# Expert FFN restructured to compute gate and up projections already transposed, removing the per-tile transposes of the hidden activations

A Trainium2 kernel in raw Bass, reviewed for correctness before it was run.

## The reference

~~~python
import numpy as np
import jax
import jax.numpy as jnp
def _softmax(x, axis=-1):
    return jax.nn.softmax(x, axis=axis)
def _gelu(x):
    return jax.nn.gelu(x, approximate=True)
def _silu(x):
    return jax.nn.silu(x)
def _sigmoid(x):
    return jax.nn.sigmoid(x)
def _layernorm(x, axis=-1, eps=1e-05):
    m = jnp.mean(x, axis=axis, keepdims=True)
    v = jnp.var(x, axis=axis, keepdims=True)
    return (x - m) / jnp.sqrt(v + eps)
def _scatter_add(tgt, idx, src, axis=0):
    return tgt.at[idx].add(src)
def _segment_sum(src, seg, n):
    return jax.ops.segment_sum(src, seg, n)
kernel_name = 'mk_xattn_ffn_d1_seqx_r4_7ac368'
def setup_inputs(seed: int=0):
    np.random.seed(seed)
    _w = jnp.asarray
    def _rec_inputs():
        import jax
        import jax.numpy as jnp
        _rk = jax.random.key(seed)
        x = -0.0002928 + 1 * jax.random.normal(jax.random.fold_in(_rk, 1), (16, 256, 256), jnp.float32)
        _lenS = 256 - jax.random.randint(jax.random.fold_in(_rk, 7), (16,), 0, max(1, 256 // 4) + 1, jnp.int32)
        _lenS2 = 256 - jax.random.randint(jax.random.fold_in(_rk, 8), (16,), 0, max(1, 256 // 4) + 1, jnp.int32)
        _ctx_1024P = jax.random.normal(jax.random.fold_in(_rk, 11), (16, 16, 256), jnp.float32)
        _ctx_1024c = jax.random.dirichlet(jax.random.fold_in(_rk, 511), 0.3 * jnp.ones((16,), jnp.float32), (16, 256))
        _ctx_1024t = jnp.einsum('bsk,bkd->bsd', _ctx_1024c, _ctx_1024P)
        _ctx_1024t = _ctx_1024t * jax.lax.rsqrt(jnp.mean(jnp.square(_ctx_1024t)) + 1e-12) * 0.953939
        ctx_1024 = -1.39393e-06 + 0.999914 * (_ctx_1024t + 0.3 * jax.random.normal(jax.random.fold_in(_rk, 611), (16, 256, 256), jnp.float32))
        _validS = jnp.arange(256)[None, :] < _lenS[:, None]
        _validS2 = jnp.arange(256)[None, :] < _lenS2[:, None]
        _causal = jnp.tril(jnp.ones((256, 256), dtype=bool))
        mask_1x1xSxS2_ik0 = jnp.where(jnp.broadcast_to(_validS2[0:1, None, None, :], (1, 1, 256, 256)), 0, 1).astype(jnp.int32)
        return (x, ctx_1024, mask_1x1xSxS2_ik0)
    x, ctx_1024, mask_1x1xSxS2_ik0 = _rec_inputs()
    def _L0_xattn_setup():
        import jax, jax.numpy as jnp
        import numpy as np
        B, T, D, H = (2, 512, 256, 16)
        DK = D // H
        key = jax.random.key(seed)
        ks = jax.random.split(key, 12)
        s = 1.0 / np.sqrt(D)
        inp = {'Q': jax.random.normal(ks[0], (B, T, D), jnp.float32), 'K': jax.random.normal(ks[1], (B, T, D), jnp.float32), 'V': jax.random.normal(ks[2], (B, T, D), jnp.float32), 'mask': jnp.tril(jnp.ones((T, T), jnp.int32))[None, None], 'Wq_w': jax.random.normal(ks[3], (D, D), jnp.float32) * s, 'Wq_b': jax.random.normal(ks[4], (D,), jnp.float32) * s, 'Wk_w': jax.random.normal(ks[5], (D, D), jnp.float32) * s, 'Wk_b': jax.random.normal(ks[6], (D,), jnp.float32) * s, 'Wv_w': jax.random.normal(ks[7], (D, D), jnp.float32) * s, 'Wv_b': jax.random.normal(ks[8], (D,), jnp.float32) * s, 'Wo_w': jax.random.normal(ks[9], (D, D), jnp.float32) * s, 'Wo_b': jax.random.normal(ks[10], (D,), jnp.float32) * s}
        return inp
    _L0_xattn_all = _L0_xattn_setup()
    _L0_xattn_in = {k: v for k, v in _L0_xattn_all.items() if k in ('Wq_w', 'Wq_b', 'Wk_w', 'Wk_b', 'Wv_w', 'Wv_b', 'Wo_w', 'Wo_b')}
    del _L0_xattn_all
    def _L0_ffn_setup():
        import jax, jax.numpy as jnp
        import numpy as np
        HIDDEN_SIZE = 256
        NUM_EXPERTS = 8
        MOE_INTERMEDIATE_SIZE = 352
        NUM_EXPERTS_PER_TOK = 2
        SHARED_EXPERT_INTERMEDIATE_SIZE = 704
        B, T = (2, 256)
        W_SCALE = 0.02
        key = jax.random.key(seed)
        ks = jax.random.split(key, 8)
        H, E, I, SI = (HIDDEN_SIZE, NUM_EXPERTS, MOE_INTERMEDIATE_SIZE, SHARED_EXPERT_INTERMEDIATE_SIZE)
        return {'x': jax.random.normal(ks[0], (B, T, H), jnp.float32), 'gate_w': jax.random.normal(ks[1], (E, H), jnp.float32) * W_SCALE, 'experts_gate_up': jax.random.normal(ks[2], (E, 2 * I, H), jnp.float32) * W_SCALE, 'experts_down': jax.random.normal(ks[3], (E, H, I), jnp.float32) * W_SCALE, 'shared_gate_w': jax.random.normal(ks[4], (SI, H), jnp.float32) * W_SCALE, 'shared_up_w': jax.random.normal(ks[5], (SI, H), jnp.float32) * W_SCALE, 'shared_down_w': jax.random.normal(ks[6], (H, SI), jnp.float32) * W_SCALE, 'shared_expert_gate_w': jax.random.normal(ks[7], (1, H), jnp.float32) * W_SCALE}
    _L0_ffn_all = _L0_ffn_setup()
    _L0_ffn_in = {k: v for k, v in _L0_ffn_all.items() if k in ('gate_w', 'experts_gate_up', 'experts_down', 'shared_gate_w', 'shared_up_w', 'shared_down_w', 'shared_expert_gate_w')}
    del _L0_ffn_all
    return {'x': x, 'ctx_1024': ctx_1024, 'mask_1x1xSxS2_ik0': mask_1x1xSxS2_ik0, 'L0_xattn_Wq_w': _L0_xattn_in['Wq_w'], 'L0_xattn_Wq_b': _L0_xattn_in['Wq_b'], 'L0_xattn_Wk_w': _L0_xattn_in['Wk_w'], 'L0_xattn_Wk_b': _L0_xattn_in['Wk_b'], 'L0_xattn_Wv_w': _L0_xattn_in['Wv_w'], 'L0_xattn_Wv_b': _L0_xattn_in['Wv_b'], 'L0_xattn_Wo_w': _L0_xattn_in['Wo_w'], 'L0_xattn_Wo_b': _L0_xattn_in['Wo_b'], 'L0_ffn_gate_w': _L0_ffn_in['gate_w'], 'L0_ffn_experts_gate_up': _L0_ffn_in['experts_gate_up'], 'L0_ffn_experts_down': _L0_ffn_in['experts_down'], 'L0_ffn_shared_gate_w': _L0_ffn_in['shared_gate_w'], 'L0_ffn_shared_up_w': _L0_ffn_in['shared_up_w'], 'L0_ffn_shared_down_w': _L0_ffn_in['shared_down_w'], 'L0_ffn_shared_expert_gate_w': _L0_ffn_in['shared_expert_gate_w']}
def reference(x, ctx_1024, mask_1x1xSxS2_ik0, L0_xattn_Wq_w, L0_xattn_Wq_b, L0_xattn_Wk_w, L0_xattn_Wk_b, L0_xattn_Wv_w, L0_xattn_Wv_b, L0_xattn_Wo_w, L0_xattn_Wo_b, L0_ffn_gate_w, L0_ffn_experts_gate_up, L0_ffn_experts_down, L0_ffn_shared_gate_w, L0_ffn_shared_up_w, L0_ffn_shared_down_w, L0_ffn_shared_expert_gate_w):
    import jax
    import jax.numpy as jnp
    def _L0_xattn_ref(Q, K, V, mask, Wq_w, Wq_b, Wk_w, Wk_b, Wv_w, Wv_b, Wo_w, Wo_b):
        import jax, jax.numpy as jnp
        import numpy as np
        B, T, D, H = (2, 512, 256, 16)
        DK = D // H
        b, tq, c = Q.shape
        tk = K.shape[1]
        q = (Q @ Wq_w + Wq_b).reshape(b, tq, H, DK).transpose(0, 2, 1, 3)
        k = (K @ Wk_w + Wk_b).reshape(b, tk, H, DK).transpose(0, 2, 1, 3)
        v = (V @ Wv_w + Wv_b).reshape(b, tk, H, DK).transpose(0, 2, 1, 3)
        scores = jnp.einsum('bhqd,bhkd->bhqk', q, k) / jnp.sqrt(jnp.float32(DK))
        scores = jnp.where(mask == 0, jnp.float32(-1000000000.0), scores)
        attn = jax.nn.softmax(scores, axis=-1)
        out = jnp.einsum('bhqk,bhkd->bhqd', attn, v)
        out = out.transpose(0, 2, 1, 3).reshape(b, tq, c)
        return out @ Wo_w + Wo_b
    def _L0_ffn_ref(x, gate_w, experts_gate_up, experts_down, shared_gate_w, shared_up_w, shared_down_w, shared_expert_gate_w):
        import jax, jax.numpy as jnp
        import numpy as np
        HIDDEN_SIZE = 256
        NUM_EXPERTS = 8
        MOE_INTERMEDIATE_SIZE = 352
        NUM_EXPERTS_PER_TOK = 2
        SHARED_EXPERT_INTERMEDIATE_SIZE = 704
        B, T = (2, 256)
        W_SCALE = 0.02
        Bx, Tx, H = x.shape
        E = gate_w.shape[0]
        I = experts_down.shape[2]
        x_flat = x.reshape(Bx * Tx, H)
        logits = x_flat @ gate_w.T
        scores = jax.nn.softmax(logits, axis=-1)
        _, topk_ids = jax.lax.top_k(scores, NUM_EXPERTS_PER_TOK)
        in_topk = jax.nn.one_hot(topk_ids, E, dtype=x.dtype).sum(axis=1)
        w = scores * in_topk
        gu = jnp.einsum('nh,eih->nei', x_flat, experts_gate_up)
        g, u = (gu[..., :I], gu[..., I:])
        h = jax.nn.silu(g) * u
        expert_out = jnp.einsum('nei,ehi->neh', h, experts_down)
        out = jnp.einsum('neh,ne->nh', expert_out, w)
        shared = jax.nn.silu(x_flat @ shared_gate_w.T) * (x_flat @ shared_up_w.T) @ shared_down_w.T
        shared_weight = jax.nn.sigmoid(x_flat @ shared_expert_gate_w.T)
        out = out + shared_weight * shared
        return out.reshape(Bx, Tx, H)
    x = x + _L0_xattn_ref(_layernorm(x, axis=-1), ctx_1024, ctx_1024, mask_1x1xSxS2_ik0, L0_xattn_Wq_w, L0_xattn_Wq_b, L0_xattn_Wk_w, L0_xattn_Wk_b, L0_xattn_Wv_w, L0_xattn_Wv_b, L0_xattn_Wo_w, L0_xattn_Wo_b)
    x = x + _L0_ffn_ref(_layernorm(x, axis=-1), L0_ffn_gate_w, L0_ffn_experts_gate_up, L0_ffn_experts_down, L0_ffn_shared_gate_w, L0_ffn_shared_up_w, L0_ffn_shared_down_w, L0_ffn_shared_expert_gate_w)
    return x
_drawn_inputs = setup_inputs
def setup_inputs(seed=0):
    import zlib
    import numpy as np
    out = dict(_drawn_inputs(seed))
    spreads = {}
    factors = {'L0_xattn_Wq_b': 4.012,
     'L0_xattn_Wk_b': 8.0,
     'L0_ffn_gate_w': 8.0,
     'L0_ffn_experts_gate_up': 8.0,
     'L0_ffn_experts_down': 8.0,
     'L0_ffn_shared_gate_w': 4.693,
     'L0_ffn_shared_up_w': 4.608,
     'L0_ffn_shared_down_w': 4.634,
     'L0_ffn_shared_expert_gate_w': 8.0}
    for name, (base, spread) in spreads.items():
        noise = np.random.default_rng([zlib.crc32(name.encode()), seed]).standard_normal(out[name].shape)
        drawn = base * np.exp(spread * noise) if base else spread * noise
        out[name] = jnp.asarray(drawn.astype(out[name].dtype))
    for name, factor in factors.items():
        out[name] = (out[name] * factor).astype(out[name].dtype)
    return out
~~~

## The kernel before

This version passed the check below.

Parts that the change does not touch are left out, as marked.

~~~python
import concourse.bass as bass
from concourse import mybir
from contextlib import ExitStack
FP32 = mybir.dt.float32
FP16 = mybir.dt.float16
BF16 = mybir.dt.bfloat16
INT32 = mybir.dt.int32
UINT32 = mybir.dt.uint32
ALU = mybir.AluOpType
ACT = mybir.ActivationFunctionType
AX = mybir.AxisListType
P = 128
D = 256
NB = 16
SEQ = 256
TOK = NB * SEQ
NT = TOK // P
TT = SEQ // P
DC = D // P
H = 16
DK = D // H
NP = H // 2
HG = 4
NE = 8
INTER = 352
NX = NE + 2
IC = [128, 128, 96]
FW = 2 * DC * INTER + len(IC) * D
NC = len(IC)
SHARED = 2 * INTER
TAIL = SHARED - 5 * P
SUP = [(0, 2 * NC), (DC * 2 * NC * P + NC * D, 2 * NC - 1)]
SDOWN = [DC * 2 * NC * P, 2 * FW - NC * D]
UP0 = DC * INTER
DOWN0 = 2 * DC * INTER
ROWS = 48
EPS = 1e-5
MASKED = 2.0 ** 30
SCALE = DK ** -0.5
BLK = 512
NBLK = TOK // BLK
BT = BLK // P
TOPK = 2
NTILE = TOPK * TOK // P + NE - 1
REGION = TOK + P
XROWS = NE * REGION
NG = NE + 1
FILL = 6
BEFORE = 7
CHUNK = 256
STEPS = [(blk, e) for blk in range(NBLK) for e in range(2)]
SW = 2 * 2 * FW
TERMS = ((0, 0), (1, 0), (0, 1))
QUARTERS = ((0, 0), (1, 1), (0, 1), (1, 0))
# ... lines 55 to 60 left out
def block_kernel(nc, x, ctx, mask, w_in, bias_in, w_o, ffn_in, gate_in, ident_in, consts_in, tri_in, out, qk_scratch,
                 m_scratch, den_scratch, hT_dram, sw_dram, expert_rows, sorted_out):
    with ExitStack() as life:
        sb = lambda stack, n, s, t: stack.enter_context(nc.sbuf_tensor(n, s, t))
        sem = lambda n: life.enter_context(nc.semaphore(n))
# ... lines 66 to 106 left out
        moe.ps_st = [life.enter_context(nc.psum_tensor(f"ps_st{i}", [P, 4 * SEQ], FP32)) for i in range(2)]
        moe.ps_o = life.enter_context(nc.psum_tensor("ps_o", [P, HG * SEQ], FP32))
        moe.ps_m = [life.enter_context(nc.psum_tensor(f"ps_m{i}", [P, 2 * SEQ], FP32)) for i in range(2)]
# ... lines 110 to 141 left out
def attention(nc, sb, sem, xr, fwh, fwl, ident, moe, x, ctx, mask, w_in, bias_in, w_o, ffn_in, gate_in, ident_in,
# ... lines 143 to 145 left out
    with ExitStack() as here:
        t = lambda n, s, d: sb(here, n, s, d)
        WA = 3 * DC * D + HG * D
        STAGE = FW // 2
# ... lines 150 to 204 left out
        WQ, WK, WV, WO = 0, DC * D, 2 * DC * D, 3 * DC * D
# ... lines 206 to 242 left out
        ITER = NB + 5
        LATE, AWAY = 1, 2
        LAG_S, LAG_T, LAG_V = 8, 20, 21
# ... lines 246 to 256 left out
        RING = ("mt", "rt", "xt", "ct", "q", "k", "v", "ht", "o", "rk")
# ... lines 258 to 295 left out
        EXTRA, EXTRA_FROM = len(halves) - NB + 1, 5
# ... lines 297 to 330 left out
        FROM, SKIP = 8 * NB + LAG_S, (143, 149, 155)
        filler = dict(zip((g for g in range(FROM, 8 * ITER) if g not in SKIP), queue))
        LAST_T = 8 * NB - 1 + LAG_T
# ... lines 334 to 356 left out
        def _(eng):
# ... lines 358 to 364 left out
            eng.dma_start(mi[:, :, :], mask.rearrange("(t p) k -> p t k", p=P)).then_inc(s_mi, 16)
            eng.dma_start(ident[:, :], ident_in).then_inc(s_id, 16)
            eng.dma_start(aw32[:, 0:WV], w_in[:, 0:WV]).then_inc(s_aw, 16)
            load_c(0)
# ... lines 369 to 393 left out
            for i in range(ITER):
# ... lines 395 to 406 left out
                if i < NB:
                    if i + 1 < NB:
                        load_c(i + 1)
                    for what, hl, s_lo, s_w in ((0, qhl, s_ql, s_qw), (1, khl, s_kl, s_kw)):
                        eng.wait_ge(s_lo, i + 1)
                        eng.dma_start(qk_scratch[i, what, :, :, :, :].rearrange("h l r t -> r h l t"),
                                      hl[:, :, :, :]).then_inc(s_w, 16)
                    if i == 0:
                        eng.wait_ge(s_const, 8)
# ... lines 416 to 553 left out
        def _(eng):
            def shared_activation(i, u):
                piece = filled(i, u)
                if piece and piece[0] == "up":
# ... lines 558 to 566 left out
                    if k >= paired:
                        rows = slice(P - TAIL, P) if merged(n, c) else slice(0, P)
                        eng.activation(gs[k % 2][rows, :], ps_g[side(k)][0:TAIL if merged(n, c) else P, :],
                                       ACT.Silu).then_inc(moe.f_si, 1)
                    elif merged(n, c):
                        eng.wait_ge(moe.f_hl, k - 1)
                        eng.activation(gs[k % 2][P - TAIL:, :], ps_g[side(k)][0:TAIL, :], ACT.Tanh, scale=0.5)
                        eng.activation(hf[k % 2][P - TAIL:, :], ps_g[side(k)][0:TAIL, :], ACT.Copy).then_inc(moe.f_si, 1)
                    else:
                        eng.activation(gs[k % 2][:, :], ps_g[side(k)][:, :], ACT.Tanh, scale=0.5).then_inc(moe.f_si, 1)
            eng.wait_ge(s_aw, 16)
            eng.activation(awh[:, 0:WV], aw32[:, 0:WV], ACT.Copy).then_inc(s_awh, 1)
# ... lines 579 to 581 left out
            for i in range(ITER):
                for u in range(8):
# ... lines 584 to 636 left out
                    if (i, u) == (0, 2):
# ... lines 638 to 646 left out
                        eng.wait_ge(s_id, 16)
                        eng.activation(identb[:, :], ident[:, :], ACT.Copy).then_inc(s_idb, 1)
                        eng.activation(identh[:, :], ident[:, :], ACT.Copy).then_inc(s_idb, 1)
                    _, st, pv = units(i, u)
                    if st:
# ... lines 652 to 660 left out
                    if piece:
# ... lines 662 to 667 left out
                        else:
                            eng.wait_ge(s_st, 8 * (NB - 1)) if n else eng.wait_ge(s_v, NB)
                        eng.activation(f_hi[n % 2][rows, c, :], hf[k % 2][rows, :], ACT.Copy).then_inc(moe.f_hh, 1)
                    if pv and pv[1] == 7:
                        b = pv[0]
# ... lines 673 to 706 left out
        def _(eng):
# ... lines 708 to 735 left out
            def shared_low(i, u):
                piece = taken(i, u, "up")
                if piece:
# ... lines 739 to 746 left out
                    low = f_hi[n % 2][0:TAIL, c, :] if merged(n, c) else f_lo[n % 2][:, c, :]
                    eng.tensor_tensor(low, hf[k % 2][rows, :], f_hi[n % 2][rows, c, :], ALU.subtract).then_inc(moe.f_hl, 1)
                piece = taken(i, u, "down")
                if piece:
# ... lines 751 to 803 left out
            for i in range(ITER):
                for u in range(8):
# ... lines 806 to 837 left out
                    for kind, b in uses(i, u):
# ... lines 839 to 878 left out
                        elif kind in ("q", "k"):
                            s_in, hl, s_out = (s_qh, qhl, s_ql) if kind == "q" else (s_kh, khl, s_kl)
                            eng.wait_ge(s_in, b + 1)
                            eng.tensor_tensor(hl[:, :, 1, :], bank((kind, b))[:, :].rearrange("p (h t) -> p h t", h=2),
                                              hl[:, :, 0, :], ALU.subtract).then_inc(s_out, 1)
                            eng.wait_ge(s_out, b + 1)
                            eng.nop().then_inc(free((kind, b)), 1)
# ... lines 886 to 919 left out
        def _(eng):
# ... lines 921 to 944 left out
            def scores_t(b, n):
# ... lines 946 to 951 left out
                for pp in range(2):
                    for hh, c in QUARTERS:
                        rows = slice(64 * hh, 64 * hh + ROWS + 1)
                        at, first = (2 * hh + pp) * SEQ, kt * P + 64 * c
                        last = mm(ps_t[64 * c:64 * c + 64, at:at + SEQ], ks[b % 3][rows, 2 * hg + pp, first:first + 64],
                                  qs[b % 3][rows, 2 * hg + pp, :], start=False, stop=pp == 1)
                last.then_inc(s_st, 1)
            def values(b, hg):
# ... lines 960 to 967 left out
                for kt in range(TT):
                    for j in range(4):
                        last = mm(ps_o[32 * j:32 * j + DK + 1, hg * SEQ:(hg + 1) * SEQ], vx[b % 3][:, kt, 4 * hg + j, :],
                                  expo[(8 * b + 2 * hg + kt) % 4][:, 2 * (j % 2) + j // 2, :], start=kt == 0, stop=kt == TT - 1)
                last.then_inc(s_pv, 1)
            def transposes(kind, b, src):
                wait_bank(eng, (kind, b))
                o = bank((kind, b))
                for dc in range(DC):
                    for tt in range(TT):
                        at = dc * SEQ + tt * P
                        last = eng.transpose(o[:, at:at + P], src[:, tt, dc * P:(dc + 1) * P], ident[:, :])
                return last
            def project(kind, b, w0, srcT, ones, bias):
                wait_bank(eng, (kind, b))
                o = bank((kind, b))
                for hh in range(2):
                    oo = o[:, hh * SEQ:(hh + 1) * SEQ]
                    mm(oo, bhl[:, bias * D + hh * P:bias * D + (hh + 1) * P], ones, start=True, stop=False)
                    for dc in range(DC):
                        at = w0 + dc * D + hh * P
                        for wl, xl in TERMS:
                            w = (awh, awl)[wl]
                            last = mm(oo, w[:, at:at + P], srcT[xl][:, dc * SEQ:(dc + 1) * SEQ], start=False,
                                      stop=dc == DC - 1 and xl == 1)
                return last
            def shared_piece(i, u):
                piece = filled(i, u)
                if piece and piece[0] == "up":
# ... lines 997 to 1003 left out
                    prior = earlier(k)
                    for half, o, s_out in ((0, ps_g[side(k)], moe.f_gd), (1, ps_u[side(k)], moe.f_ud)):
                        if merged(n, c) and half:
                            continue
# ... lines 1008 to 1034 left out
            for i in range(ITER):
                for u in range(8):
# ... lines 1037 to 1042 left out
                    for kind, b in uses(i, u):
                        if kind == "o":
                            wait_bank(eng, (kind, b))
                            eng.wait_ge(s_onl, b + 1)
                            for tt in range(TT):
                                o = bank((kind, b))[:, tt * D:(tt + 1) * D]
                                mm(o, ones, bhl[:, 3 * D:4 * D], start=True, stop=False)
                                for hg in range(HG):
                                    for wl, xl in TERMS:
                                        w = (woh, wol)[wl]
                                        last = mm(o, (onh, onl)[xl][:, hg, tt * P:(tt + 1) * P],
                                                  w[:, hg * D:(hg + 1) * D], start=False,
                                                  stop=hg == HG - 1 and xl == 1)
                            last.then_inc(s_o, 1)
                        elif kind == "ht":
# ... lines 1058 to 1078 left out
                        elif kind == "mt":
                            wait_bank(eng, (kind, b))
                            eng.wait_ge(s_mx, 8 * b + 8)
                            for tt in range(TT):
                                last = eng.transpose(bank((kind, b))[0:H, tt * P:(tt + 1) * P], mx[b % 2][:, tt, :], ident[:, :])
                            last.then_inc(s_mt, 1)
                        elif kind == "xt":
# ... lines 1086 to 1103 left out
                        elif kind == "v":
# ... lines 1105 to 1107 left out
                            for tt in range(TT):
                                o = bank((kind, b))[:, tt * D:(tt + 1) * D]
                                mm(o, ones, bhl[:, 2 * D:3 * D], start=True, stop=False)
                                for dc in range(DC):
                                    for wl, xl in TERMS:
                                        w = (awh, awl)[wl]
                                        at = dc * SEQ + tt * P
                                        last = mm(o, cT[xl][:, at:at + P], w[:, WV + dc * D:WV + (dc + 1) * D],
                                                  start=False, stop=dc == DC - 1 and xl == 1)
                            last.then_inc(s_v, 1)
                    if (i, u) == (0, 2):
                        wait_bank(eng, "mask")
                        eng.wait_ge(s_mbf, 1)
                        for kt in range(TT):
                            for qt in range(TT):
                                at = kt * SEQ + qt * P
                                last = eng.transpose(bank("mask")[:, at:at + P], nz[:, qt, kt * P:(kt + 1) * P], ident[:, :])
                        last.then_inc(s_mbT, 1)
                        wait_bank(eng, "any")
                        for qt in range(TT):
                            last = mm(bank("any")[:, qt * P:(qt + 1) * P], anyq[:, qt:qt + 1].broadcast_to([P, P]), ident[:, :],
                                      start=True, stop=True)
                        last.then_inc(s_anyb, 1)
# ... lines 1131 to 1137 left out
def route(eng, link, moe, b, s_sel):
    rows = slice(TT * b, TT * b + TT)
    eng.wait_ge(moe.s_ex, 2 * b + 2)
    link(eng.tensor_reduce(moe.tot[:, :], moe.ex[:, :, :], axis=AX.X, op=ALU.add))
# ... lines 1142 to 1173 left out
def slots_of(eng, link, moe, b):
    rows = slice(TT * b, TT * b + TT)
    link(eng.tensor_tensor(moe.pick[:, :, :, :], moe.chosen[:, :, :, :],
                           moe.place[:, :, :].unsqueeze(1).broadcast_to([P, TOPK, TT, NE]), ALU.mult))
    link(eng.tensor_reduce(moe.slotf[:, :, :], moe.pick[:, :, :, :], axis=AX.X, op=ALU.add))
    eng.tensor_copy(moe.slot[:, :, rows], moe.slotf[:, :, :]).then_inc(moe.s_slot, 1)
def scatter(eng, moe, b, hrow, expert_rows):
    eng.wait_ge(moe.s_slot, b + 1)
    for tt in range(TT):
        for j in range(TOPK):
            n = TT * b + tt
            eng.indirect_dma_start(expert_rows, bass.IndirectOffsetOnAxis(moe.slot[:, j, n:n + 1], 0),
                                   hrow[:, tt, :], None).then_inc(moe.s_sc[b % 3], 16)
def exponentials(eng, moe, b):
# ... lines 1188 to 1196 left out
def router(eng, moe, ps, hT):
    for tt in range(TT):
        for dc in range(DC):
            for wl, xl in TERMS:
                last = eng.matmul(ps[:, 16 * tt:16 * tt + NG], hT[:, xl, dc, tt * P:(tt + 1) * P],
                                  (moe.gh, moe.gl)[wl][:, dc, :], start=dc == 0 and (wl, xl) == (0, 0),
                                  stop=dc == DC - 1 and xl == 1)
    return last
def shared_weights(eng, moe, sw_dram, i):
    cols = slice(i * CHUNK, (i + 1) * CHUNK)
    part = sum(cols.start >= end for end in (SDOWN[0], SUP[1][0], SDOWN[1]))
    eng.dma_start(moe.sw[:, :, cols], sw_dram[:, :, cols].rearrange("l p w -> p l w")).then_inc(moe.f_w[part], 16)
# ... lines 1209 to 1221 left out
def shared_up(eng, moe, n, c, half, o):
    blk, e = STEPS[n]
    first, blocks = SUP[e]
    col = (blocks // 2 + c) if half else blocks - 1 if merged(n, c) else c
    for dc in range(DC):
        at = first + (dc * blocks + col) * P
        for wl, xl in TERMS:
            last = eng.matmul(o[:, :], moe.sw[:, wl, at:at + P], moe.hT[blk % 2][:, :, xl, dc, :],
                              start=dc == 0 and (wl, xl) == (0, 0), stop=dc == DC - 1 and xl == 1)
    return last
def shared_down(eng, moe, n, j, o, hh, hl):
    e = STEPS[n][1]
    for c in range(NC):
        at = SDOWN[e] + c * D
        for wl, xl in ((0, 0), (1, 0)) if merged(n, c) else TERMS:
            last = eng.matmul(o, (hh, hl)[xl][:, c, j * P:(j + 1) * P], moe.sw[:, wl, at:at + D],
                              start=c == 0 and (wl, xl) == (0, 0),
                              stop=c == NC - 1 and (wl, xl) == ((1, 0) if merged(n, c) else (0, 1)))
    return last
def ffn(nc, sb, sem, xr, fwh, fwl, ident, moe, consts_in, hT_dram, sw_dram, expert_rows, sorted_out, out):
    identh, best, wshared, slot = moe.identh, moe.best, moe.wshared, moe.slot
    if True:
        NGB = 5
# ... lines 1245 to 1263 left out
        packed = packed.bitcast(UINT32)
        flat_expo = [e[:, :, :].rearrange("p a t -> p (a t)") for e in moe.expo]
        halfs = [e.bitcast(FP16) for e in flat_expo]
        xg = [halfs[0][:, 2 * D * i:2 * D * (i + 1)] for i in range(3)]
        xgT = [h.rearrange("p (l c t) -> p l c t", l=2, c=DC) for h in (halfs[0][:, 6 * D:8 * D], halfs[1][:, 0:2 * D])]
        ys = [flat_expo[1][:, D * (i + 1):D * (i + 2)] for i in range(3)]
        ya = [y.rearrange("p (j d) -> p j d", j=TOPK)
              for y in (flat_expo[2][:, 0:2 * D], flat_expo[2][:, 2 * D:4 * D], flat_expo[3][:, 0:2 * D],
                        flat_expo[3][:, 2 * D:4 * D], moe.vx[0][:, 0:2 * D])]
        gs, hf, hh, hl = moe.gs, moe.hf, moe.hh, moe.hl
        ps_g, ps_u, ps_d = moe.ps_g, moe.ps_u, moe.ps_d
        half_of = lambda ps: ps[:, :].bitcast(FP16)
        f_c, f_after = moe.f_c, moe.f_after
        f_pad = sem("f_pad"); f_emap = sem("f_emap")
        f_rows = sem("f_rows")
        f_gd, f_ud, f_si, f_hf, f_hh = moe.f_gd, moe.f_ud, moe.f_si, moe.f_hf, moe.f_hh
        f_hl, f_dn, f_acc = moe.f_hl, moe.f_dn, moe.f_acc
        f_out = sem("f_out")
        f_dch = sem("f_dch")
        r_x = [sem(f"r_x{i}") for i in range(3)]
        r_t = sem("r_t"); r_tx = sem("r_tx"); r_g = sem("r_g"); r_u = sem("r_u"); r_si = sem("r_si"); r_hf = sem("r_hf")
        r_ht = sem("r_ht"); r_hh = sem("r_hh"); r_hl = sem("r_hl"); r_y = sem("r_y"); r_ys = sem("r_ys")
        r_pad = sem("r_pad")
        r_st = [sem(f"r_st{i}") for i in range(3)]
        r_ga = [sem(f"r_ga{i}") for i in range(NGB)]
        r_add = sem("r_add")
        block = moe.block
        @block.sync
        def _(eng):
            def load(k):
                if k == 0:
                    eng.wait_ge(f_after, 2)
                    for e in range(NE):
                        end = eng.value_load(after[0:1, e:e + 1], min_val=e * REGION, max_val=e * REGION + TOK)
                        eng.dma_start(expert_rows[bass.ds(end, P), :], zero_row[:, :]).then_inc(f_pad, 16)
                    for i in range(3):
                        eng.wait_ge(moe.s_sc[i], 64 * len(range(i, NB, 3)))
                    eng.wait_ge(f_pad, 16 * NE)
                    eng.wait_ge(f_rows, 1)
                at = eng.value_load(rowmap[0:1, k:k + 1], min_val=0, max_val=XROWS - P)
                if k >= 3:
                    eng.wait_ge(r_t, k - 2)
                eng.dma_start(xg[k % 3][:, :], expert_rows[bass.ds(at, P), :]).then_inc(r_x[k % 3], 16)
            for k in range(NTILE):
                load(k)
# ... lines 1309 to 1318 left out
        def _(eng):
            for k in range(NTILE):
                eng.wait_ge(r_ys, k + 1)
                eng.dma_start(sorted_out[k * P:(k + 1) * P, :], ys[k % 3][:, :]).then_inc(r_st[k % 3], 16)
            for i in range(3):
                eng.wait_ge(r_st[i], 16 * len(range(i, NTILE, 3)))
            eng.wait_ge(f_rows, 2)
            for n in range(NT):
                if n >= NGB:
                    eng.wait_ge(r_add, n - NGB + 1)
                for j in range(2):
                    eng.indirect_dma_start(ya[n % NGB][:, j, :], None, sorted_out,
                                           bass.IndirectOffsetOnAxis(packed[:, j, n:n + 1], 0)).then_inc(r_ga[n % NGB], 16)
        @block.scalar
        def _(eng):
            def shared(n):
                for c in range(NC):
                    k = NC * n + c
                    rows = slice(P - TAIL, P) if merged(n, c) else slice(0, P)
                    eng.wait_ge(f_gd, k + 1)
                    if k >= 2:
                        eng.wait_ge(f_hf, k - 1)
                    eng.activation(gs[k % 2][rows, :], ps_g[k % 2][0:TAIL if merged(n, c) else P, :], ACT.Silu).then_inc(f_si, 1)
                    eng.wait_ge(f_hf, k + 1)
                    if n >= 2:
                        eng.wait_ge(f_dn, 2 * (n - 1))
                    eng.activation(hh[n % 2][rows, c, :], hf[k % 2][rows, :], ACT.Copy).then_inc(f_hh, 1)
            for n in range(FILL, BEFORE):
                shared(n)
            for k in range(NTILE + 2):
                if k < NTILE:
                    eng.wait_ge(r_g, k + 1)
                    if k >= 2:
                        eng.wait_ge(r_hf, k - 1)
                    else:
                        eng.wait_ge(f_hf, NC * BEFORE)
                    eng.activation(gs[k % 2][:, 0:INTER], ps_g[k % 2][:, 0:INTER], ACT.Silu).then_inc(r_si, 1)
                if 0 <= k - 1 < NTILE:
                    eng.wait_ge(r_ht, k)
                    if k - 1 >= 2:
                        eng.wait_ge(r_y, k - 2)
                    else:
                        eng.wait_ge(f_dn, 2 * BEFORE)
                    eng.activation(hh[(k - 1) % 2][:, :, 0:P],
                                   ps_d[1 + (k - 1) % 2][:, 0:3 * P].rearrange("p (c t) -> p c t", c=3),
                                   ACT.Copy).then_inc(r_hh, 1)
                if 0 <= k - 2 < NTILE:
                    eng.wait_ge(r_y, k - 1)
                    if k - 2 >= 3:
                        eng.wait_ge(r_st[(k - 2) % 3], 16 * ((k - 2) // 3))
                    eng.activation(ys[(k - 2) % 3][:, :], ps_d[3][:, 0:D], ACT.Copy).then_inc(r_ys, 1)
            for n in range(BEFORE, len(STEPS)):
                shared(n)
        @block.vector
        def _(eng):
            chain = [0]
            def link(ins):
                chain[0] += 1
                ins.then_inc(f_dch, 1)
                eng.wait_ge(f_dch, chain[0])
            def tables():
                c3 = cmp_[:, :].rearrange("p (e n) -> p e n", e=NE)
                link(eng.tensor_tensor(held[:, :], moe.base, regions, ALU.subtract))
                link(eng.tensor_tensor(c3, held[:, :].unsqueeze(2).broadcast_to([P, NE, NT]),
                                       tile_starts.unsqueeze(1).broadcast_to([P, NE, NT]), ALU.is_gt))
                link(eng.tensor_reduce(ntl[:, :], c3, axis=AX.X, op=ALU.add))
# ... lines 1385 to 1419 left out
            def combine(n):
                blk, e = STEPS[n]
                for j in range(BT):
# ... lines 1423 to 1428 left out
                    tile = xr[:, BT * blk + j, :]
                    src = ps_d[2 * (n % 2) + j // 2][:, (j % 2) * D:(j % 2 + 1) * D]
                    last = eng.scalar_tensor_tensor(tile, src, wshared[:, BT * blk + j:BT * blk + j + 1], tile, ALU.mult, ALU.add)
                    if j % 2:
                        last.then_inc(f_acc, 1)
                combined[0] = n + 1
            def shared(n, also=iter(())):
                for c in range(NC):
                    k = NC * n + c
                    rows = slice(P - TAIL, P) if merged(n, c) else slice(0, P)
                    eng.wait_ge(f_si, k + 1)
                    if not merged(n, c):
                        eng.wait_ge(f_ud, ups(n, c))
                    if k >= 2:
                        eng.wait_ge(f_hl, k - 1)
                    up = ps_g if merged(n, c) else ps_u
                    eng.tensor_tensor(hf[k % 2][rows, :], up[k % 2][rows, :], gs[k % 2][rows, :], ALU.mult).then_inc(f_hf, 1)
                    eng.wait_ge(f_hh, k + 1)
                    low = hh[n % 2][0:TAIL, c, :] if merged(n, c) else hl[n % 2][:, c, :]
                    eng.tensor_tensor(low, hf[k % 2][rows, :], hh[n % 2][rows, c, :], ALU.subtract).then_inc(f_hl, 1)
                    next(also, None)
            def gathered(n):
                eng.wait_ge(r_ga[n % NGB], 32 * (n // NGB + 1))
                tile = xr[:, n, :]
                if combined[0] > 2 * (n // BT):
                    eng.wait_ge(f_acc, 2 * min(combined[0], 2 * (n // BT) + 2))
                link(eng.scalar_tensor_tensor(tile, ya[n % NGB][:, 0, :], best[:, n, 0:1], tile, ALU.mult, ALU.add))
                eng.scalar_tensor_tensor(tile, ya[n % NGB][:, 1, :], best[:, n, 1:2], tile, ALU.mult, ALU.add)\
                    .then_inc(r_add, 1)
                added[0] = n + 1
            sorting = tables()
            eng.wait_ge(moe.s_st, 8 * NB)
            next(sorting)
            shared_gate(eng, link, moe, range(2 * TT * FILL - 2 * TT, NT))
            for n in range(FILL, BEFORE):
                shared(n, sorting)
                combine(n - 1)
            combine(BEFORE - 1)
            for i in range(2):
                eng.memset(hf[i][:, INTER:3 * P], 0.0).then_inc(r_pad, 1)
            eng.wait_ge(r_pad, 2)
            def transposed(k):
                eng.wait_ge(r_t, k + 1)
                if k >= 2:
                    eng.wait_ge(r_u, k - 1)
                eng.tensor_copy(xgT[k % 2][:, :, :, :],
                                half_of(ps_d[0])[:, 0:4 * P].rearrange("p (l c t) -> p l c t", l=2, c=DC)).then_inc(r_tx, 1)
            transposed(0)
            for k in range(NTILE + 1):
                if k < NTILE:
                    eng.wait_ge(r_si, k + 1)
                    eng.wait_ge(r_u, k + 1)
                    if k >= 2:
                        eng.wait_ge(r_ht, k - 1)
                    eng.tensor_tensor(hf[k % 2][:, 0:INTER], ps_u[k % 2][:, 0:INTER], gs[k % 2][:, 0:INTER],
                                      ALU.mult).then_inc(r_hf, 1)
                if k + 1 < NTILE:
                    transposed(k + 1)
                if k % 4 == 3:
                    next(sorting, None)
                if k:
                    b = k - 1
                    eng.wait_ge(r_hh, b + 1)
                    eng.tensor_tensor(hl[b % 2][:, :, 0:P], ps_d[1 + b % 2][:, 0:3 * P].rearrange("p (c t) -> p c t", c=3),
                                      hh[b % 2][:, :, 0:P], ALU.subtract).then_inc(r_hl, 1)
            for n in range(BEFORE, len(STEPS)):
                shared(n)
                if n > BEFORE:
                    combine(n - 1)
                    while added[0] < (4 * (n - BEFORE)):
                        gathered(added[0])
            combine(len(STEPS) - 1)
        @block.tensor
        def _(eng):
            mm = eng.matmul
            def up(n):
                blk, e = STEPS[n]
                if e == 0:
                    eng.wait_ge(moe.f_ht[blk % 2], 16 * (blk // 2 + 1))
                for c in range(NC):
                    k = NC * n + c
                    for half, o, s_out in ((0, ps_g[k % 2], f_gd), (1, ps_u[k % 2], f_ud)):
                        if merged(n, c) and half:
                            continue
                        if n == BEFORE and c < 2:
                            eng.wait_ge(r_hf, NTILE)
                        elif n == FILL and c < 2:
                            eng.wait_ge(f_hf, k - 1)
                        else:
                            eng.wait_ge(f_si if half == 0 and not merged(n - (c < 2), (c + 1) % NC) else f_hf, k - 1)
                        shared_up(eng, moe, n, c, half, o).then_inc(s_out, 1)
            def down(n):
                eng.wait_ge(f_hl, NC * n + NC)
                if n == FILL - 1:
                    eng.wait_ge(moe.s_free[0], moe.ring_uses[0])
                    eng.wait_ge(moe.s_free[1], moe.ring_uses[1])
                eng.wait_ge(f_acc, 2 * (n - 1))
                if n == BEFORE:
                    eng.wait_ge(r_ys, NTILE)
                    eng.wait_ge(r_hl, NTILE)
                for j in range(BT):
                    last = shared_down(eng, moe, n, j, ps_d[2 * (n % 2) + j // 2][:, (j % 2) * D:(j % 2 + 1) * D],
                                       hh[n % 2], hl[n % 2])
                    if j % 2:
                        last.then_inc(f_dn, 1)
            for n in range(FILL, BEFORE):
                up(n)
                down(n - 1)
            down(BEFORE - 1)
            expert = [None]
            def rows_T(k):
                eng.wait_ge(r_x[k % 3], 16 * (k // 3 + 1))
                if k:
                    eng.wait_ge(r_tx, k)
                else:
                    eng.wait_ge(f_acc, 2 * BEFORE)
                for part in range(2):
                    for dc in range(DC):
                        at = part * DC + dc
                        last = eng.transpose(half_of(ps_d[0])[:, at * P:(at + 1) * P],
                                             xg[k % 3][:, at * P:(at + 1) * P], identh[:, :])
                last.then_inc(r_t, 1)
            eng.wait_ge(f_emap, 1)
            experts = {}
            rows_T(0)
            for k in range(NTILE + 2):
                if k < NTILE:
                    experts[k] = e = eng.value_load(emap[0:1, k:k + 1], min_val=0, max_val=NE - 1)
                    eng.wait_ge(r_tx, k + 1)
                    for w0, o, s_out in ((0, ps_g[k % 2], r_g), (UP0, ps_u[k % 2], r_u)):
                        if k >= 2:
                            eng.wait_ge(r_si if w0 == 0 else r_hf, k - 1)
                        else:
                            eng.wait_ge(f_hf, NC * BEFORE)
                        for dc in range(DC):
                            for wl, xl in TERMS:
                                last = mm(o[:, 0:INTER], xgT[k % 2][:, xl, dc, :],
                                          (fwh, fwl)[wl][:, bass.ds(e, 1), w0 + dc * INTER:w0 + (dc + 1) * INTER],
                                          start=dc == 0 and (wl, xl) == (0, 0), stop=dc == DC - 1 and xl == 1)
                        last.then_inc(s_out, 1)
                if 0 <= k - 1 < NTILE:
                    b = k - 1
                    eng.wait_ge(r_hf, b + 1)
                    if b >= 2:
                        eng.wait_ge(r_hl, b - 1)
                    for c in range(3):
                        last = eng.transpose(ps_d[1 + b % 2][:, c * P:(c + 1) * P], hf[b % 2][:, c * P:(c + 1) * P],
                                             ident[:, :])
                    last.then_inc(r_ht, 1)
                if k + 1 < NTILE:
                    rows_T(k + 1)
                if 0 <= k - 2 < NTILE:
                    b = k - 2
                    eng.wait_ge(r_hl, b + 1)
                    if b:
                        eng.wait_ge(r_ys, b)
                    e = experts.pop(b)
                    for c in range(3):
                        at = DOWN0 + c * D
                        for wl, xl in TERMS:
                            last = mm(ps_d[3][:, 0:D], (hh, hl)[xl][b % 2][:, c, 0:P],
                                      (fwh, fwl)[wl][:, bass.ds(e, 1), at:at + D],
                                      start=c == 0 and (wl, xl) == (0, 0), stop=c == 2 and xl == 1)
                    last.then_inc(r_y, 1)
            for n in range(BEFORE, len(STEPS)):
                up(n)
                if n > BEFORE:
                    down(n - 1)
            down(len(STEPS) - 1)
def kernel(x, ctx_1024, mask_1x1xSxS2_ik0, L0_xattn_Wq_w, L0_xattn_Wq_b, L0_xattn_Wk_w, L0_xattn_Wk_b,
           L0_xattn_Wv_w, L0_xattn_Wv_b, L0_xattn_Wo_w, L0_xattn_Wo_b, L0_ffn_gate_w, L0_ffn_experts_gate_up,
           L0_ffn_experts_down, L0_ffn_shared_gate_w, L0_ffn_shared_up_w, L0_ffn_shared_down_w,
           L0_ffn_shared_expert_gate_w):
    import numpy as np
    import concourse.bacc as bacc
    from concourse.bass_utils import run_bass_kernel_spmd
    a = np.asarray
    halves = np.concatenate([np.arange(hh * DK + d, D, 2 * DK) for hh in range(2) for d in range(DK)])
    def rows(w):
        return a(w).reshape(DC, P, -1).transpose(1, 0, 2).reshape(P, -1)
    w_in = np.concatenate([rows(a(L0_xattn_Wq_w)[:, halves]), rows(a(L0_xattn_Wk_w)[:, halves]), rows(L0_xattn_Wv_w)], 1)
    bias = np.concatenate([a(L0_xattn_Wq_b)[halves], a(L0_xattn_Wk_b)[halves], a(L0_xattn_Wv_b), a(L0_xattn_Wo_b)])[None]
    w_o = np.zeros((HG, 4, 32, D), np.float32)
    w_o[:, :, 0:DK] = a(L0_xattn_Wo_w).reshape(HG, 4, DK, D)
    w_o = w_o.reshape(HG, P, D).transpose(1, 0, 2).reshape(P, HG * D)
    ffn_w = np.zeros((NX, P, FW), np.float32)
    for e in range(NE):
        ffn_w[e, :, 0:UP0] = rows(a(L0_ffn_experts_gate_up)[e, :INTER].T)
        ffn_w[e, :, UP0:DOWN0] = rows(a(L0_ffn_experts_gate_up)[e, INTER:].T)
        padded = np.zeros((len(IC) * P, D), np.float32)
        padded[0:INTER] = a(L0_ffn_experts_down)[e].T
        ffn_w[e, :, DOWN0:] = padded.reshape(len(IC), P, D).transpose(1, 0, 2).reshape(P, -1)
    gate, up, down = a(L0_ffn_shared_gate_w).T, a(L0_ffn_shared_up_w).T, a(L0_ffn_shared_down_w).T
    cut, end = NC * P, SHARED - TAIL
# ... lines 1623 to 1641 left out
    d = {k: nc.dram_tensor(k, v.shape, mybir.dt.from_np(v.dtype), kind="ExternalInput").ap() for k, v in arrays.items()}
    out = nc.dram_tensor("out_dram", (TOK, D), FP32, kind="ExternalOutput").ap()
    qk_scratch = nc.dram_tensor("qk_scratch", (NB, 2, 2, 2, P, SEQ), FP16, kind="Internal").ap()
    m_scratch = nc.dram_tensor("m_scratch", (NB, H, SEQ), FP16, kind="Internal").ap()
    sw_dram = nc.dram_tensor("sw_dram", (2, P, 2 * FW), FP16, kind="Internal").ap()
    hT_dram = nc.dram_tensor("hT_dram", (NB, P, 2 * DC * SEQ), FP16, kind="Internal").ap()
    den_scratch = nc.dram_tensor("den_scratch", (NB, 2, H * SEQ), FP32, kind="Internal").ap()
    expert_rows = nc.dram_tensor("expert_rows", (XROWS, 2 * D), FP16, kind="Internal").ap()
    sorted_out = nc.dram_tensor("sorted_out", (NTILE * P, D), FP32, kind="Internal").ap()
# ... lines 1651 to 1656 left out
~~~

## The change

The routed-expert loop used to produce the hidden activations as tokens by features, then transpose them on the tensor engine before the down projection. This version makes the expert weights the stationary operand, so gate and up come out with features on partitions and tokens along the free axis, in three 128-feature chunks. The high and low FP16 halves are then split straight from `hf` in SBUF. That removes the transposes, the padding memsets and the `r_ht`/`r_pad` semaphores, and the down projection takes only the real rows of each chunk.

~~~diff
--- before.py
+++ after.py
@@ -1281,10 +1281,9 @@
         f_out = sem("f_out")
         f_dch = sem("f_dch")
         r_x = [sem(f"r_x{i}") for i in range(3)]
         r_t = sem("r_t"); r_tx = sem("r_tx"); r_g = sem("r_g"); r_u = sem("r_u"); r_si = sem("r_si"); r_hf = sem("r_hf")
-        r_ht = sem("r_ht"); r_hh = sem("r_hh"); r_hl = sem("r_hl"); r_y = sem("r_y"); r_ys = sem("r_ys")
-        r_pad = sem("r_pad")
+        r_hh = sem("r_hh"); r_hl = sem("r_hl"); r_y = sem("r_y"); r_ys = sem("r_ys")
         r_st = [sem(f"r_st{i}") for i in range(3)]
         r_ga = [sem(f"r_ga{i}") for i in range(NGB)]
         r_add = sem("r_add")
         block = moe.block
@@ -1351,17 +1350,16 @@
                     if k >= 2:
                         eng.wait_ge(r_hf, k - 1)
                     else:
                         eng.wait_ge(f_hf, NC * BEFORE)
-                    eng.activation(gs[k % 2][:, 0:INTER], ps_g[k % 2][:, 0:INTER], ACT.Silu).then_inc(r_si, 1)
+                    eng.activation(gs[k % 2][:, 0:NC * P], ps_g[k % 2][:, 0:NC * P], ACT.Silu).then_inc(r_si, 1)
                 if 0 <= k - 1 < NTILE:
-                    eng.wait_ge(r_ht, k)
+                    eng.wait_ge(r_hf, k)
                     if k - 1 >= 2:
                         eng.wait_ge(r_y, k - 2)
                     else:
                         eng.wait_ge(f_dn, 2 * BEFORE)
-                    eng.activation(hh[(k - 1) % 2][:, :, 0:P],
-                                   ps_d[1 + (k - 1) % 2][:, 0:3 * P].rearrange("p (c t) -> p c t", c=3),
+                    eng.activation(hh[(k - 1) % 2][:, :, 0:P], hf[(k - 1) % 2][:, 0:NC * P].rearrange("p (c t) -> p c t", c=NC),
                                    ACT.Copy).then_inc(r_hh, 1)
                 if 0 <= k - 2 < NTILE:
                     eng.wait_ge(r_y, k - 1)
                     if k - 2 >= 3:
@@ -1463,11 +1461,8 @@
             for n in range(FILL, BEFORE):
                 shared(n, sorting)
                 combine(n - 1)
             combine(BEFORE - 1)
-            for i in range(2):
-                eng.memset(hf[i][:, INTER:3 * P], 0.0).then_inc(r_pad, 1)
-            eng.wait_ge(r_pad, 2)
             def transposed(k):
                 eng.wait_ge(r_t, k + 1)
                 if k >= 2:
                     eng.wait_ge(r_u, k - 1)
@@ -1477,20 +1472,18 @@
             for k in range(NTILE + 1):
                 if k < NTILE:
                     eng.wait_ge(r_si, k + 1)
                     eng.wait_ge(r_u, k + 1)
-                    if k >= 2:
-                        eng.wait_ge(r_ht, k - 1)
-                    eng.tensor_tensor(hf[k % 2][:, 0:INTER], ps_u[k % 2][:, 0:INTER], gs[k % 2][:, 0:INTER],
+                    eng.tensor_tensor(hf[k % 2][:, 0:NC * P], ps_u[k % 2][:, 0:NC * P], gs[k % 2][:, 0:NC * P],
                                       ALU.mult).then_inc(r_hf, 1)
                 if k + 1 < NTILE:
                     transposed(k + 1)
                 if k % 4 == 3:
                     next(sorting, None)
                 if k:
                     b = k - 1
                     eng.wait_ge(r_hh, b + 1)
-                    eng.tensor_tensor(hl[b % 2][:, :, 0:P], ps_d[1 + b % 2][:, 0:3 * P].rearrange("p (c t) -> p c t", c=3),
+                    eng.tensor_tensor(hl[b % 2][:, :, 0:P], hf[b % 2][:, 0:NC * P].rearrange("p (c t) -> p c t", c=NC),
                                       hh[b % 2][:, :, 0:P], ALU.subtract).then_inc(r_hl, 1)
             for n in range(BEFORE, len(STEPS)):
                 shared(n)
                 if n > BEFORE:
@@ -1524,9 +1517,8 @@
                     eng.wait_ge(moe.s_free[1], moe.ring_uses[1])
                 eng.wait_ge(f_acc, 2 * (n - 1))
                 if n == BEFORE:
                     eng.wait_ge(r_ys, NTILE)
-                    eng.wait_ge(r_hl, NTILE)
                 for j in range(BT):
                     last = shared_down(eng, moe, n, j, ps_d[2 * (n % 2) + j // 2][:, (j % 2) * D:(j % 2 + 1) * D],
                                        hh[n % 2], hl[n % 2])
                     if j % 2:
@@ -1559,37 +1551,30 @@
                         if k >= 2:
                             eng.wait_ge(r_si if w0 == 0 else r_hf, k - 1)
                         else:
                             eng.wait_ge(f_hf, NC * BEFORE)
-                        for dc in range(DC):
-                            for wl, xl in TERMS:
-                                last = mm(o[:, 0:INTER], xgT[k % 2][:, xl, dc, :],
-                                          (fwh, fwl)[wl][:, bass.ds(e, 1), w0 + dc * INTER:w0 + (dc + 1) * INTER],
-                                          start=dc == 0 and (wl, xl) == (0, 0), stop=dc == DC - 1 and xl == 1)
+                        for c in range(NC):
+                            for dc in range(DC):
+                                at = w0 + dc * INTER + c * P
+                                for wl, xl in TERMS:
+                                    last = mm(o[:, c * P:(c + 1) * P], (fwh, fwl)[wl][:, bass.ds(e, 1), at:at + P],
+                                              xgT[k % 2][:, xl, dc, :], start=dc == 0 and (wl, xl) == (0, 0),
+                                              stop=dc == DC - 1 and xl == 1)
                         last.then_inc(s_out, 1)
-                if 0 <= k - 1 < NTILE:
-                    b = k - 1
-                    eng.wait_ge(r_hf, b + 1)
-                    if b >= 2:
-                        eng.wait_ge(r_hl, b - 1)
-                    for c in range(3):
-                        last = eng.transpose(ps_d[1 + b % 2][:, c * P:(c + 1) * P], hf[b % 2][:, c * P:(c + 1) * P],
-                                             ident[:, :])
-                    last.then_inc(r_ht, 1)
                 if k + 1 < NTILE:
                     rows_T(k + 1)
                 if 0 <= k - 2 < NTILE:
                     b = k - 2
                     eng.wait_ge(r_hl, b + 1)
                     if b:
                         eng.wait_ge(r_ys, b)
                     e = experts.pop(b)
-                    for c in range(3):
-                        at = DOWN0 + c * D
+                    for c in range(NC):
+                        at, real = DOWN0 + c * D, slice(0, IC[c])
                         for wl, xl in TERMS:
-                            last = mm(ps_d[3][:, 0:D], (hh, hl)[xl][b % 2][:, c, 0:P],
-                                      (fwh, fwl)[wl][:, bass.ds(e, 1), at:at + D],
-                                      start=c == 0 and (wl, xl) == (0, 0), stop=c == 2 and xl == 1)
+                            last = mm(ps_d[3][:, 0:D], (hh, hl)[xl][b % 2][real, c, 0:P],
+                                      (fwh, fwl)[wl][real, bass.ds(e, 1), at:at + D],
+                                      start=c == 0 and (wl, xl) == (0, 0), stop=c == NC - 1 and xl == 1)
                     last.then_inc(r_y, 1)
             for n in range(BEFORE, len(STEPS)):
                 up(n)
                 if n > BEFORE:
~~~

## The check

The check is the build for the chip, then a run in the instruction-level simulator with its race detector on. The run must end, and the outputs must be finite and agree with the reference within bounds. The ways it can end:

A. it passes
B. a data race: two accesses to the same memory (SBUF, PSUM or DRAM) that nothing orders, a PSUM bank conflict among them
C. a semaphore race: a wait that different increments can meet, or an increment or clear that is not ordered with a wait and can change what the wait sees
D. deadlock or hang: instructions wait on each other for ever, whether the build finds the cycle, the simulator stops, or the run times out
E. NaN or inf turns up in an output or on the way
F. wrong values: finite, but they differ from the reference by more than the check allows
G. a read of memory that was never written or still holds another tile's data, or an access out of bounds
H. the build refuses the kernel: no space, an operand or instruction that the hardware rules do not allow, or a check of the builder such as low-precision accumulation
I. the chip stops the program with an error

## The review, before the run

**Layout.** `mm(o[:, c * P:(c + 1) * P], W[:, e, at:at + P], xgT[...])` gives out[feature, token].
- After the split, `hh[p, c, t]` holds feature c·128+p, which matches the packing of the down weights at `DOWN0 + c * D`.
- The `(wl, xl)` pairing is right after the operand swap.

**Chunk 2 over-read.** INTER is 352, so chunk 2 spans columns 256..383 and takes 32 columns from the next block.
- The furthest read is UP0+352+256+128 = 1440, below FW = 2176. It stays inside the same expert and in loaded weights.
- Partitions 96..127 of that chunk are finite junk of ordinary size.
- `real = slice(0, IC[c])` keeps 96 rows of both operands, so the junk never reaches the sum. The memset is not needed.

**PSUM.** Each of `ps_g` and `ps_u` is one 512-column bank, and 384 columns are used.
- The three groups in a bank run one after another, so a later `start` clears only the bits of finished groups. `project` already does this.
- Reuse is guarded by `r_si` and `r_hf` at k-1, as before.
- `ps_d[1]` and `ps_d[2]` are idle in the expert phase. Dropping `wait_ge(r_hl, NTILE)` in `down` is safe, because the tensor loop already waited for r_hl = 71 at b = 70.

**gs.** It is written 384 wide, and the shared path uses 512. Reuse waits `r_hf` at k-1.

**hh.** ACT waits `r_hf, k` for its data, then `r_y, k - 2` before overwriting. That `r_y` follows the tensor's wait on `r_hl`, so both the matmul reads and the vector read of the old `hh` are finished.

**hl.** sub(b) waits `r_hh, b + 1`. ACT gave that only after `r_y` at b-1, so down(b-2) has finished.

**hf, the least trusted place.** mult(k) writes `hf[k % 2]`. The earlier readers are ACT's copy(k-2) and the vector's own sub(k-2).
- The copy is covered: vector trip k-1 waits `r_hh, k - 1`.
- For sub(k-2), `wait_ge(r_ht, k - 1)` was removed and no `r_hl` wait replaced it.
- The remaining waits, `r_si` and `r_u` at k+1, carry only sub(k-3). The tensor sees `r_hl` = k-1 at the end of its trip k, after it has posted `r_u`. ACT's `r_y` = k-2 means down(k-3).
- For k = 2, mult(2) therefore follows sub(0) by program order alone.
- The shared path does wait on its own subtract here: `eng.wait_ge(f_hl, k - 1)`.
- This is a write after a read on one in-order engine. The later instruction's writes trail the earlier one's reads. The measured hazard on the Trainium skill's "VectorE: DVE Perf Modes" page is a same-engine read after write.
- The same-engine read after write in the new code, mult(b) to sub(b), is ordered through `r_hf`, ACT and `r_hh`.
- `combine` already trusts in-order completion, with one `f_acc` increment for two instructions.
- A checker that demands a semaphore for every same-engine conflict would report this pair.

**Deadlock.** Down(k-2) needs sub(k-2), which needs copy(k-2) and mult(k-2). Vector trip k-1 also needs `r_u` = k and `r_t` = k+1, both posted in tensor trip k-1 or earlier. ACT trip k-1 needs down(k-3) at most, which is tensor trip k-1. There is no cycle.

**Leaving the phase.** ACT ends on `r_y` = 71, which covers every subtract. `f_si` then orders the first shared writes to `hf`. `up(BEFORE)` waits `r_hf, NTILE`.

**Build.** The stationary operand is now [128, 1, 128] with a register offset. The same dynamic slice was accepted as the moving operand. It has 128 columns of presumably FP16 weights, as the old matmul against the FP16 `xgT` suggests. A small doubt remains.

**Numerics.** The hi/lo products and FP32 accumulation are the same as before.

Chances: A 56%, B 31%, C 1%, D 2%, E 1%, F 3%, G 1%, H 4%, I 1%.

Forecast: A

## The result

The version failed with a data race.

~~~text
RaceCondition: Single-core race (core 0)
WRITE(qk1) without proper synchronization with prior op READ(qk1) which is DVE instruction #846, but this WRITE is only synchronized with DVE instructions through #845.
Prior Instruction I-13405 : DVE TensorTensor wait:S[r_hh]>=1 out=[dt.float16@hl0_set:[[1536, 128], [512, 3], [1, 128]]] in=[dt.float32@qk1_set+1024:[[2048, 128], [1, 384]], dt.float16@awl_set:[[1536, 128], [512, 3], [1, 128]]] op=AluOpType.subtract  update:S[r_hl]++1
Current Instruction I-13408 : DVE TensorTensor wait:S[r_u]>=3 out=[dt.float32@qk1_set+1024:[[2048, 128], [1, 384]]] in=[dt.float32@ps_st0_set+512:[[1024, 128], [1, 384]], dt.float32@maskq_set:[[512, 128], [1, 384]]] op=AluOpType.mult  update:S[r_hf]++1
~~~

## The repair

A later version passed the same check. Against the failing version:

~~~diff
--- before.py
+++ after.py
@@ -1467,18 +1467,20 @@
                 if k >= 2:
                     eng.wait_ge(r_u, k - 1)
                 eng.tensor_copy(xgT[k % 2][:, :, :, :],
                                 half_of(ps_d[0])[:, 0:4 * P].rearrange("p (l c t) -> p l c t", l=2, c=DC)).then_inc(r_tx, 1)
             transposed(0)
             for k in range(NTILE + 1):
                 if k < NTILE:
                     eng.wait_ge(r_si, k + 1)
                     eng.wait_ge(r_u, k + 1)
+                    if k >= 2:
+                        eng.wait_ge(r_hl, k - 1)
                     eng.tensor_tensor(hf[k % 2][:, 0:NC * P], ps_u[k % 2][:, 0:NC * P], gs[k % 2][:, 0:NC * P],
                                       ALU.mult).then_inc(r_hf, 1)
                 if k + 1 < NTILE:
                     transposed(k + 1)
                 if k % 4 == 3:
                     next(sorting, None)
                 if k:
                     b = k - 1
                     eng.wait_ge(r_hh, b + 1)
~~~

## Why

**The fault.** The change moved the source of the vector engine's subtract. Before it, sub(b) read `ps_d[1 + b % 2]` in PSUM, and the reader of `hf` was the tensor engine's transpose. `eng.wait_ge(r_ht, k - 1)` guarded mult(k) against that transpose. Now sub(b) reads `hf[b % 2][:, 0:NC * P]` itself, and so does the scalar engine's copy. The `r_ht` wait went away with the transposes, and nothing took its place in front of the multiply that overwrites `hf[k % 2]`.

**The pair in the message.**
- The prior instruction waits `r_hh` >= 1. That is `eng.wait_ge(r_hh, b + 1)` with b = 0, so it is sub(0), issued in vector trip k = 1.
- The current instruction waits `r_u` >= 3. That is `eng.wait_ge(r_u, k + 1)` with k = 2, so it is mult(2).
- Both touch `qk1_set+1024`, 384 float32 columns on 128 partitions. That is `hf[0]`, since 0 % 2 = 2 % 2 = 0.

**Why no wait covers it.** In vector trip 1 the order is mult(1), the `tensor_copy` of transposed(2), then sub(0).
- Mult(2) waits for `r_u` = 3, posted in tensor trip 2. That trip first waits `eng.wait_ge(r_tx, k + 1)`, which is 3, the increment of transposed(2).
- Sub(0) is signalled only by `r_hl`. Tensor trip 2 waits for `r_hl` >= 1 only in its `0 <= k - 2` branch, after it has posted `r_u` = 3.
- `r_si` = 3 reaches back to mult(0) through `r_hf` and to tensor trip 2 through `r_g`, no further.

The known order thus ends at transposed(2), directly before sub(0). This fits "only synchronized with DVE instructions through #845", with sub(0) as #846. The message does not name #845, so identifying it with transposed(2) is a reading of the code.

The scalar copy(0) is not in conflict. Sub(0) had already waited `r_hh` >= 1, earlier in the vector queue.

The same gap is present at every k from 2 to 70. The tool reports the pair at k = 2, the earliest.

**The repair.** It adds only these lines before the multiply:

`if k >= 2:`
`eng.wait_ge(r_hl, k - 1)`

Each sub posts `r_hl` once, in order, so `r_hl` >= k - 1 means sub(0) to sub(k-2) have completed. Mult(k) then starts after the last read of `hf[k % 2]`. The wait names the completion of the very instruction in the message, so it creates the missing order and does not merely hide the pair from the checker. It cannot deadlock by itself, because sub(k-2) stands one trip earlier in the same queue.

No other line differs. The passing run therefore also clears the rest of the change as far as this check reaches: the swapped operands, the register-offset stationary slice, the over-read of chunk 2, the partial-row down projection and the dropped `wait_ge(r_hl, NTILE)`.

**Not settled.** The evidence does not show whether the unordered pair would ever give wrong numbers. The failing run ended at the race report, and no output values are shown.

## On a chip

Nothing shown settles whether a chip would be harmed. The Trainium skill's "VectorE: DVE Perf Modes" page says that the drain between vector instructions is not a data-visibility fence, but its measured stale data are for a read after a write, not for this write after a read. Harm would need mult(2) to write elements of `hf[0]` that sub(0) had not yet read.

## The review in hindsight

The review found the exact pair and then forecast A. It wrote "For k = 2, mult(2) therefore follows sub(0) by program order alone", and gave B 31%. The wrong step was to rest the forecast on this, two bullets later: "This is a write after a read on one in-order engine. The later instruction's writes trail the earlier one's reads." That assumed the check accepts program order between two vector instructions for a write after a read, an assumption that no vector line printed supports.

The support it cited does not fit. In `combine`, one `f_acc` increment stands for two instructions, but somebody waits for an increment posted at or after the access. Here mult(2) waits for nothing posted at or after sub(0).

The review also quoted the evidence against itself. In the shared path, `eng.wait_ge(f_hl, k - 1)` stands before the multiply into `hf[k % 2]`. The scalar copy's read is already covered there by `eng.wait_ge(f_hh, k + 1)` in the earlier trip. The `f_hl` wait is left with only the vector engine's own subtract to order, which is the same write after read. A kernel that had passed the check carried that wait in the sister loop, which does not prove that the check asks for it but should have weighed more towards B.

## What to carry to other kernels

When a change gives a buffer a new reader, list its readers afresh and find, for each, the completion that the next writer waits for. A wait removed together with an old reader may leave the new one unguarded. In this run the race detector asked for this even though reader and writer both sit on the vector engine: check whether the next write waits for an increment that the read posts on its completion. An increment on a trailing nop, with neither a wait for the earlier instruction nor a drain in front of it, is not a completion signal on a chip. If a sister loop waits for its own engine's semaphore at the same place, ask which access that wait orders before leaving it out.
